# A change to a kernel

A Trainium2 kernel in raw Bass. Each change is traced through the code before it is run; then its result is given, and at the end why.

## The inputs

From the reference program:

~~~python
kernel_name = 'mk_xattn_ffn_d2_seqx_r8_34bc14'
~~~

The reference program's inputs, by name, type and shape:

~~~text
x: float32 [1, 1024, 128]
ctx_1024: float32 [1, 6404, 128]
mask_BxS2_ik0: int32 [1, 6404]
L0_xattn_Wq: float32 [128, 128]
L0_xattn_bq: float32 [128]
L0_xattn_Wk: float32 [128, 128]
L0_xattn_bk: float32 [128]
L0_xattn_Wv: float32 [128, 128]
L0_xattn_bv: float32 [128]
L0_ffn_norm_scale: float32 [128]
L0_ffn_wg: float32 [128, 16]
L0_ffn_bg: float32 [16]
L0_ffn_w1: float32 [16, 128, 256]
L0_ffn_b1: float32 [16, 256]
L0_ffn_w2: float32 [16, 128, 128]
L0_ffn_b2: float32 [16, 128]
L1_xattn_ln_l_w: float32 [128]
L1_xattn_ln_l_b: float32 [128]
L1_xattn_ln_c_w: float32 [128]
L1_xattn_ln_c_b: float32 [128]
L1_xattn_Wq: float32 [128, 1024]
L1_xattn_Wkv: float32 [128, 2048]
L1_xattn_Wo: float32 [1024, 128]
L1_xattn_bo: float32 [128]
L1_ffn_Wg: float32 [128, 8]
L1_ffn_We: float32 [8, 128, 128]
~~~

## The kernel

This version passes the check below. Parts that the changes do not touch are left out, as marked.

~~~python
import math
from contextlib import ExitStack
import concourse.bass as bass
from concourse import mybir
F32 = mybir.dt.float32
F16 = mybir.dt.float16
BF16 = mybir.dt.bfloat16
I32 = mybir.dt.int32
ALU = mybir.AluOpType
ACT = mybir.ActivationFunctionType
AX = mybir.AxisListType
P = 128
SQ = 1024
QT = SQ // P
SK = 6404
KT = -(-SK // P)
KC = -(-SK // 512)
KT4 = 4 * KC
KPAD = KT4 * P
LAST = SK - (KT - 1) * P
D = 128
H = 16
W0 = 8
QUADS = H // 4
D1 = 64
VW = 2 * D1 + 1
VW0 = 2 * W0 + 1
# ... lines 28 to 39 left out
SA = 16.0
SW = 256.0
SCORE = SA * SA
# ... lines 43 to 53 left out
C_ADD_K = C_NLOW_Q + 1
C_ADD_Q = C_ADD_K + 1
# ... lines 56 to 65 left out
PROJ = 3 * KC + 2
AHEAD = 3
def build(nc, x, ctx, ctx_t, mask, consts, mask_sel, w0, b0, bv0, norm_scale, wg0, bg0, ew0, b2,
          ln1, w1, wo, bo, wg1, we1, out):
    with ExitStack() as stack:
# ... lines 71 to 74 left out
        def sem(name):
            return stack.enter_context(nc.semaphore(name))
# ... lines 77 to 84 left out
        class Region:
            def __init__(self, of, at=0):
                self.of, self.at = of, at
            def take(self, n, dt=F32):
                words = n if dt in (F32, I32) else -(-n // 2)
                v = self.of[:, self.at:self.at + words]
                self.at += words
                return v if dt == F32 else v.bitcast(dt)
# ... lines 93 to 95 left out
        v0_at = r.at
        v0 = r.take(KT4 * H * (VW0 + 1), F16).rearrange("p (t h w) -> p t h w", h=H, w=VW0 + 1)
# ... lines 98 to 103 left out
        qz_at = r.at
        qz = r.take(H * SQ, F16).rearrange("p (h n) -> p h n", h=H)
        ks_at = r.at
        ks = r.take(QUADS * KPAD, F16).rearrange("p (g n) -> p g n", g=QUADS)
        assert r.at <= ARENA
# ... lines 109 to 113 left out
        yf = r.take(2 * 512).rearrange("p (b n) -> p b n", b=2)
        cbn = r.take(KT4 * 6).rearrange("p (t s) -> p t s", s=6)
        r = Region(arena, v0_at)
        mask_i = r.take(512, I32)[0:KC, :]
        msel_f = r.take(KC * P)[0:KC, :]
# ... lines 119 to 124 stand in the diff
        mp = probs[:, :, :].rearrange("p b n -> p (b n)")[:, 0:KC * H * 2].rearrange(
            "p (c h q) -> p c h q", h=H, q=2)
        r = Region(arena)
        mstage = r.take(COPIED * SQ, F16).rearrange("p (k n) -> p k n", k=COPIED)
        mtop = [r.take(COPIED * SQ, F16).rearrange("p (k n) -> p k n", k=COPIED) for _ in range(2)]
        maxsel = xhat[:, :, :].rearrange("p (b t) d -> p b t d", b=2)
        h0 = xhat
# ... lines 132 to 144 left out
        assert r.at <= W1_AT
        r = Region(arena, W1_AT)
        w1_hi = r.take(2 * H * P + H * D1, F16)
        w1_lo = r.take(2 * H * P + H * D1, F16)
        w1f_at = r.at
        w1f = r.take(2 * H * P + H * D1)
# ... lines 151 to 156 left out
        r = Region(arena, w1f_at + 2 * H * P + H * D1)
        lat_hi = r.take(SQ, F16)
        lat_lo = r.take(SQ, F16)
        q1_hi = r.take(2 * SQ, F16).rearrange("p (b n) -> p b n", b=2)
        q1_lo = r.take(2 * SQ, F16).rearrange("p (b n) -> p b n", b=2)
        v1b = r.take(KT4 * (VW + 1), F16).rearrange("p (t w) -> p t w", w=VW + 1)
        probs1 = [probs[:, 0, :], probs[:, 1, :], r.take(SQ), r.take(SQ)]
        proj_f = r.take(4 * 256).rearrange("p (b n) -> p b n", b=4)
        acc_f = r.take(QT * VW).rearrange("p (q w) -> p q w", w=VW)
        acc_s = r.take(QT * D1).rearrange("p (q w) -> p q w", w=D1)
# ... lines 167 to 169 left out
        k1 = r.take(2 * KPAD, F16).rearrange("p (b n) -> p b n", b=2)
# ... lines 171 to 173 left out
        v1 = [v1a, v1b]
# ... lines 175 to 191 left out
        mx = r.take(H * QT)
        rec = r.take(QT)
# ... lines 194 to 216 left out
        S = psum("S", [P, 2, SQ], F32)
        A = psum("A", [P, 4, 512], F32)
        S4 = S[:, :, :].rearrange("p b (c n) -> p (b c) n", n=512)
        T4 = A[:, :, :]
# ... lines 221 to 268 left out
        maxT_ready = sem("maxT_ready")
        maxT_read = sem("maxT_read")
        scores_ready = [sem("scores_ready0"), sem("scores_ready1")]
        exp_done = [sem("exp_done0"), sem("exp_done1")]
        clipped = sem("clipped")
# ... lines 274 to 280 stand in the diff
        head_done = sem("head_done")
        v1_last = sem("v1_last")
        w1_split = sem("w1_split")
        v1_const = sem("v1_const")
        proj_psum = sem("proj_psum")
        proj_hi = sem("proj_hi")
        proj_read = sem("proj_read")
        proj_done = sem("proj_done")
# ... lines 289 to 317 left out
        def _(sp):
# ... lines 319 to 323 left out
            sp.dma_start(c_raw[0:LAST, KT - 1, :], ctx[full:SK, :]).then_inc(ld_ctx, 16)
            sp.wait_ge(attn0_done, 1)
            for dst, src in ((b2s, b2), (nscale, norm_scale), (wg0s, wg0), (bg0s, bg0)):
                sp.dma_start(dst, src).then_inc(ld_ffn0, 16)
# ... lines 328 to 331 left out
            with sp.Fori(0, E0 // EWBUF - 1) as i:
# ... lines 333 to 336 left out
            for dst, src in ((wos, wo), (we1s, we1), (bo1, bo), (wg1s, wg1)):
                sp.dma_start(dst, src).then_inc(ld_end, 16)
# ... lines 339 to 342 left out
        def _(pool):
            steps = [0]
            def step(ins):
                steps[0] += 1
                ins.then_inc(pool_step, 1)
                pool.wait_ge(pool_step, steps[0])
            nc.gpsimd.memset(c_raw[:, KT - 1:KT4, :], 0.0).then_inc(raw_zeroed, 1)
            pool.sem_inc(cn_done, 2)
            def cn_low(c, b):
                n = bass.ds(512 * c, 512)
                pool.wait_ge(yf_ready, c + 3)
                pool.wait_ge(cn_done, c + 2)
                nc.gpsimd.tensor_tensor(cn_lo[:, n], yf[:, b, :], cn_hi[:, n], ALU.subtract).then_inc(cn_done, 1)
            with pool.Fori(0, KC // 2) as i:
                for b in range(2):
                    cn_low(2 * i + b, b)
            cn_low(KC - 1, 0)
            pool.wait_ge(w0_split, 2)
            nc.gpsimd.memset(v0[:, :, :, 2 * W0:VW0], 1.0).then_inc(v0_ones, 1)
            pool.wait_ge(ld_w1, 32)
# ... lines 363 to 369 stand in the diff
                nc.gpsimd.tensor_tensor(o, f, h, ALU.subtract).then_inc(proj_done, 1)
            def slots1(h, b, c, u, first=None, last=False):
                n = h * PROJ + 3 * c + (2 if first is None else first)
                flat = proj_f.rearrange("p b n -> p (b n)")
                if u < 2:
                    k = k1[D1:P, b, bass.ds(512 * c + 256 * u, 256)]
                    low(n + u, k, proj_f[D1:P, u, :], k)
                elif u == 2 and not last:
                    v = v1[b][:, bass.ds(4 * c, 4), :]
                    low(n + 2, v[:, :, 0:D1], proj_f[:, 2, :].rearrange("p (t w) -> p t w", w=D1), v[:, :, D1:2 * D1])
                elif u == 2:
                    v = v1[b][:, 4 * c:4 * c + 2, :]
                    pool.wait_ge(proj_done, n + 5)
# ... lines 383 to 389 stand in the diff
                elif first is not None:
                    q = slice(first * 512, first * 512 + 512)
                    low(n + 3, q1_lo[:, b, q], flat[:, 0:512], q1_hi[:, b, q])
            def output1(h):
                if isinstance(h, int) and h >= H - 2:
                    pool.wait_ge(proj_done, H * PROJ + 3)
                    pool.wait_ge(head_done, h + 1)
                else:
                    pool.wait_ge(proj_done, (h + 2) * PROJ + 8 + 3)
                pool.wait_ge(acc_copied, h + 1)
                nc.gpsimd.tensor_tensor(acc_s, acc_f[:, :, 0:D1], acc_f[:, :, D1:2 * D1], ALU.add)\
# ... lines 401 to 403 left out
                nc.gpsimd.tensor_tensor(o1[:, :, bass.ds(D1 * h, D1)], acc_s,
                                        rec.unsqueeze(2).to_broadcast([P, QT, D1]), ALU.mult).then_inc(head_done, 1)
            def projections1(h, b, out_head=None):
                for c in range(2):
                    for u in range(4):
                        slots1(h, b, c, u, c)
                if out_head is not None:
                    output1(out_head)
                with pool.Fori(2, KC - 1) as c:
                    for u in range(3):
                        if u == 0 and out_head is not None:
                            pool.wait_ge(head_done, out_head + 2)
# ... lines 416 to 422 stand in the diff
                projections1(2 * pair + 1, 1, 2 * pair - 1)
                projections1(2 * pair + 2, 0, 2 * pair)
            projections1(H - 1, 1, H - 3)
            output1(H - 2)
# ... lines 427 to 431 left out
        def _(act):
            for dst, src, s in ((w0f, w0, ld_w0), (b0s, b0, ld_b0), (bvs, bv0, ld_b0),
                                (mask_i, mask, ld_mask), (msel_f, mask_sel, ld_mask), (cT, ctx_t, ld_ctx_t)):
                act.dma_start(dst, src).then_inc(s, 16)
            act_sqrt(act, 1, xstd, xvar)
            act.wait_ge(hatT_ready, 1)
            nc.scalar.activation(xT_hi, S[:, 0, :], ACT.Copy, scale=SA).then_inc(hatT_copied, 1)
            act.wait_ge(ld_ctx_t, 16)
            for i in range(4):
                nc.scalar.activation(cT_hi[:, i * PIECE:(i + 1) * PIECE], cT[:, i * PIECE:(i + 1) * PIECE],
                                     ACT.Copy, scale=SA).then_inc(cT_hi_ready, 1)
            act_sqrt(act, 2, cstd, cvar)
            act.sem_inc(yf_ready, 2)
            def scaled(c, b):
                act.wait_ge(tr_done, c + 3)
                act.wait_ge(cn_done, c + 1)
                nc.scalar.activation(cn_hi[:, bass.ds(512 * c, 512)], S4[:, b, :], ACT.Identity, bias=ln1c[:, 3:4],
                                     scale=ln1c[:, 2:3])
                nc.scalar.activation(yf[:, b, :], S4[:, b, :], ACT.Identity, bias=ln1c[:, 3:4],
                                     scale=ln1c[:, 2:3]).then_inc(yf_ready, 1)
            with act.Fori(0, KC // 2) as i:
# ... lines 453 to 455 left out
            for g in range(QUADS):
# ... lines 457 to 459 left out
                nc.scalar.activation(probs[:, g % 2, :], S[:, g % 2, :], ACT.Identity, bias=qkcol[:, g:g + 1],
                                     scale=SA / (SA * SW * math.sqrt(W0))).then_inc(q0_f, 1)
            act.sem_inc(k0_f, 4)
            act.sem_inc(exp_done[0], 2)
            def attention0(C0, NC):
                with act.Fori(0, NC) as c:
                    for g in range(QUADS):
                        act.wait_ge(k0_psum, 4 * c + g + 1)
                        act.wait_ge(k0_done, 4 * c + g + 1)
                        nc.scalar.activation(kf[:, g, :], S4[:, g, :], ACT.Identity, bias=qkcol[:, QUADS + g:QUADS + g + 1],
                                             scale=1.0 / SW).then_inc(k0_f, 1)
                    for u in range(4):
                        act.wait_ge(v0_psum, 4 * c + u + 1)
                        nc.scalar.activation(v0[:, 4 * (C0 + c) + u, :, W0:2 * W0],
                                             T4[:, u, 0:D].rearrange("p (h w) -> p h w", w=W0),
                                             ACT.Copy, scale=1.0 / SW).then_inc(v0_hi, 1)
                nc.scalar.preload_act_table(ACT.Exp)
                act.sem_inc(mx_copied, COPIED)
                def copied(h, c, k, dst):
                    act.wait_ge(mx_psum, (h * NC + c) * 4 + k + 1)
                    nc.scalar.activation(dst[:, k, :], M4[k].rearrange("p m n -> p (m n)"), ACT.Copy,
                                         scale=1.0 / SCORE).then_inc(mx_copied, 1)
                with act.Fori(0, H // 2) as pair:
                    for a in range(2):
                        h = 2 * pair + a
                        act.wait_ge(mx_top, 2 * h + 2)
                        for k in range(COPIED):
                            copied(h, 0, k, mtop[a])
                        with act.Fori(1, NC) as c:
                            for k in range(COPIED):
# ... lines 490 to 502 stand in the diff
                attention0(KC - WINDOW, WINDOW)
            with act.Else():
                attention0(0, KC)
            act_sqrt(act, 3, xstd, xvar)
            act_sqrt(act, 4, xstd, xvar)
            act.wait_ge(hatT_ready, 2)
            nc.scalar.copy(fT, S[:, 0, :]).then_inc(hatT_copied, 1)
# ... lines 510 to 512 left out
            nc.scalar.copy(gT, S[0:E0, 0, :]).then_inc(gateT_copied, 1)
            nc.scalar.preload_act_table(ACT.Sigmoid)
            with act.Fori(0, E0 // EWBUF) as i:
                for b in range(EWBUF):
# ... lines 517 to 524 left out
                    act.wait_ge(a_ready, e + 1)
                    nc.scalar.activation(fsig[b % 2], fa[b % 2], ACT.Sigmoid, scale=ALPHA).then_inc(sig_ready, 1)
            act_sqrt(act, 5, xstd, xvar)
            act_sqrt(act, 6, xstd, xvar)
            act.wait_ge(hatT_ready, 3)
# ... lines 530 to 571 stand in the diff
                nc.scalar.activation(probs1[u % 4], S[:, u % 2, :], ACT.Exp, bias=shift1,
                                     scale=1.0 / (SCORE * math.sqrt(D1))).then_inc(exp_done[1], 1)
            def copy_sums(h):
                act.wait_ge(pv_done[1], (h + 1) * KT4 + 4)
                act.wait_ge(head_done, h + 1)
                for k in range(3):
                    q = slice(3 * k, min(3 * k + 3, QT))
                    w = (q.stop - q.start) * VW
                    last = nc.scalar.copy(acc_f[:, q, :], T4[:, k, 0:w].rearrange("p (q w) -> p q w", w=VW))
                last.then_inc(acc_copied, 1)
            def head1(h, hb, first_head=False, last_head=False):
                def chunk(c, first=None, last=False):
                    for u in range(4):
                        if first == 0 and u == 0 and not first_head:
                            copy_sums(h - 1)
                        if not last_head:
                            slots1(h + 1, 1 - hb, c, u, first, last)
                        if not (last and last_head and u >= 4 - AHEAD):
                            exp1(h * KT4 + 4 * c + u + AHEAD, u + AHEAD)
                chunk(0, 0)
                chunk(1, 1)
                with act.Fori(2, KC - 1) as c:
                    chunk(c)
# ... lines 595 to 608 stand in the diff
            head1(1, 1)
            with act.Fori(1, H // 2 - 1) as pair:
                for a in range(2):
                    head1(2 * pair + a, a)
            head1(H - 2, 0)
            head1(H - 1, 1, last_head=True)
            copy_sums(H - 1)
            for c in range(8):
                act.wait_ge(oT_ready, c + 1)
                nc.scalar.copy(oT[:, c, :], S[:, c % 2, :]).then_inc(oT_copied, 1)
            act_sqrt(act, 7, xstd, xvar)
            act.wait_ge(hatT_ready, 4)
            nc.scalar.copy(xT1, S[:, 0, :]).then_inc(hatT_copied, 1)
# ... lines 622 to 624 left out
        def _(pe):
            def transposes(n, src, dst):
                pe.wait_ge(hat_ready, n)
                for t in range(QT):
                    last = nc.tensor.transpose(dst[:, t * P:(t + 1) * P], src[:, t, :], ident)
# ... lines 630 to 637 left out
            pe.sem_inc(tr_done, 2)
# ... lines 639 to 644 left out
            with pe.Fori(0, KC // 2) as i:
# ... lines 646 to 666 left out
            def attention0(C0, NC):
# ... lines 668 to 685 left out
                pe.wait_ge(k0_done, 4 * NC + 4)
                pe.wait_ge(v0_done, 4 * NC + 4)
                with pe.Fori(0, H) as h:
                    with pe.Fori(0, NC) as c:
                        for k in range(4):
                            if k < COPIED:
                                pe.wait_ge(mx_copied, (h * NC + c) * COPIED + k + 1)
                            else:
                                pe.wait_ge(mx_read, h * NC + c + 1)
# ... lines 695 to 711 left out
                def pv0(g, u, h, t, a):
# ... lines 713 to 719 left out
                    last.then_inc(pv_done[0], 1)
                pe.sem_inc(pv_done[0], 4)
# ... lines 722 to 725 left out
                def quad0(quad, last_quad):
                    for j in range(4):
                        h = quad * 4 + j
                        def chunk(c, last):
                            for u in range(4):
# ... lines 731 to 736 left out
                                if not last and u == 0:
                                    pe.wait_ge(acc_zero, h + 1)
# ... lines 739 to 762 left out
            for t in range(QT):
                last = nc.tensor.matmul(T4[:, t // 4, (t % 4) * P:(t % 4 + 1) * P], gT[:, t * P:(t + 1) * P], b2s,
                                        start=True, stop=True)
            last.then_inc(b2_ready, 1)
            def expert_h(e, b, i):
                pe.wait_ge(ld_ew[b], 16 * i + 16)
                pe.wait_ge(h_read, e + 1)
                for ab in range(2):
                    for half in range(2):
                        n = slice(half * 512, half * 512 + 512)
# ... lines 773 to 775 left out
            def expert_y(e, b):
                pe.wait_ge(s_ready, e + 3)
                pe.wait_ge(y_added, e + 1)
                for t in range(QT):
                    last = nc.tensor.matmul(T4[:, t // 4, (t % 4) * P:(t % 4 + 1) * P], fs[:, t * P:(t + 1) * P],
# ... lines 781 to 783 left out
            with pe.Fori(0, E0 // EWBUF - 1) as i:
# ... lines 785 to 795 left out
            pe.wait_ge(hatT_copied, 5)
            pe.wait_ge(v1_const, 1)
            def free_bank(n, u, early):
                if not early:
                    pe.wait_ge(proj_read, n + 1)
# ... lines 801 to 807 stand in the diff
                k = bass.ds(512 * c + 256 * half, 256)
                split_product(bank[:, 0:256], wk1_hi[:, h, :], wk1_lo[:, h, :], cn_hi[:, k], cn_lo[:, k])\
                    .then_inc(proj_psum, 1)
            def v1_slot(h, n, c, last, early):
                bank = free_bank(n, 2, early)
                for u in range(3 if last else 4):
                    t = bass.ds(512 * c + P * u, P)
                    o = bank[:, u * D1:(u + 1) * D1]
                    nc.tensor.matmul(o, cn_hi[:, t], wv1_hi[:, h, :], start=(u == 0), stop=False, skip_group_check=True)
                    nc.tensor.matmul(o, cn_hi[:, t], wv1_lo[:, h, :], start=False, stop=False, skip_group_check=True)
                    end = nc.tensor.matmul(o, cn_lo[:, t], wv1_hi[:, h, :], start=False, stop=True,
                                           skip_group_check=True)
                end.then_inc(proj_psum, 1)
            def q1_slot(h, n, half, early):
                bank = free_bank(n, 3, early)
                k = slice(half * 512, half * 512 + 512)
                split_product(bank, wq1_hi[:, h, :], wq1_lo[:, h, :], lat_hi[:, k], lat_lo[:, k])\
                    .then_inc(proj_psum, 1)
            def slots1(h, c, u, first=None, last=False, early=False):
                n = h * PROJ + 3 * c + (2 if first is None else first)
                if u < 2:
                    k1_slot(h, n + u, c, u, early)
                elif u == 2:
                    v1_slot(h, n + 2, c, last, early)
                elif first is not None:
                    q1_slot(h, n + 3, first, early)
            def scores1(g, u, hb, t):
                pe.wait_ge(exp_done[1], g + 1)
                for half in range(2):
                    n = slice(half * 512, half * 512 + 512)
                    k = k1[:, hb, bass.ds(P * t, P)]
                    nc.tensor.matmul(S[:, u % 2, n], k, q1_hi[:, hb, n], start=True, stop=False)
                    last = nc.tensor.matmul(S[:, u % 2, n], k, q1_lo[:, hb, n], start=False, stop=True)
                last.then_inc(scores_ready[1], 1)
            def pv1(g, u, hb, t, first):
                pe.wait_ge(low_ready[1], g + 1)
                for q in range(QT):
                    at = (q % 3) * VW
                    o = T4[:, q // 3, at:at + VW]
                    nc.tensor.matmul(o, hi(probs1[u], q), v1[hb][:, t, 0:VW], start=(first and q % 3 == 0),
# ... lines 848 to 850 left out
                last.then_inc(pv_done[1], 1)
            def head1(h, hb, first_head=False, last_head=False):
                def chunk(c, first=None, last=False):
                    for u in range(4):
# ... lines 855 to 859 left out
                        elif not last_head:
                            pe.wait_ge(proj_done, (h + 1) * PROJ + 8 + 3)
                            scores1(h * KT4 + t + AHEAD, u + AHEAD, 1 - hb, u + AHEAD - 4)
                        if first == 0 and u == 0:
                            pe.wait_ge(proj_done, (h + 1) * PROJ + 3)
# ... lines 865 to 872 left out
            pe.sem_inc(pv_done[1], 4)
# ... lines 874 to 881 left out
            pe.wait_ge(proj_done, 8 + 3)
# ... lines 883 to 919 left out
        def _(dve):
            steps = [0]
            norms = [0]
            def step(ins):
                steps[0] += 1
                ins.then_inc(dve_step, 1)
                dve.wait_ge(dve_step, steps[0])
# ... lines 927 to 960 left out
            nc.vector.tensor_tensor(w0_lo, w0f, w0_hi, ALU.subtract).then_inc(w0_split, 1)
# ... lines 962 to 969 left out
            for i, scale in ((0, SA / math.sqrt(W0)), (1, SA)):
                c = slice(i * QUADS, (i + 1) * QUADS)
                add = cst[:, C_ADD_Q if i == 0 else C_ADD_K:][:, 0:1]
# ... lines 973 to 975 left out
            nc.vector.scalar_tensor_tensor(out=xT_lo, in0=S[:, 0, :], scalar=SA, in1=xT_hi, op0=ALU.mult,
                                           op1=ALU.subtract).then_inc(hatT_copied, 1)
# ... lines 978 to 997 left out
            dve.sem_inc(k0_done, 4)
            dve.sem_inc(v0_done, 4)
# ... lines 1000 to 1028 left out
            nc.vector.tensor_tensor(window[0:1, :], key, x_ok, ALU.mult).then_inc(window_ready, 1)
            def attention0(C0, NC):
                dve.wait_ge(cT_hi_ready, 4)
                n = slice(512 * C0, 512 * (C0 + NC))
                nc.vector.scalar_tensor_tensor(out=cT_lo[:, n], in0=cT[:, n], scalar=SA, in1=cT_hi[:, n],
                                               op0=ALU.mult, op1=ALU.subtract).then_inc(cT_hi_ready, 1)
                dve.wait_ge(cT_hi_ready, 5)
                with dve.Fori(0, NC) as c:
# ... lines 1037 to 1040 left out
                    for g in range(QUADS):
                        dve.wait_ge(k0_hi, 4 * c + g + 1)
                        nc.vector.scalar_tensor_tensor(out=ks[:, g, n], in0=ks[:, g, n], scalar=cst[:, C_NLOW_K:C_NLOW_K + 1],
                                                       in1=kf[:, g, :], op0=ALU.mult, op1=ALU.add).then_inc(k0_done, 1)
                    for u in range(4):
                        v = v0[:, 4 * (C0 + c) + u, :, :]
                        dve.wait_ge(v0_hi, 4 * c + u + 1)
                        nc.vector.scalar_tensor_tensor(out=v[:, :, 0:W0], in0=T4[:, u, 0:D].rearrange("p (h w) -> p h w", w=W0),
                                                       scalar=1.0 / SW, in1=v[:, :, W0:2 * W0], op0=ALU.mult,
                                                       op1=ALU.subtract).then_inc(v0_done, 1)
                dve.wait_ge(k0_done, 4 * NC + 4)
                step(nc.vector.memset(probs[:, :, :], -3.0e38))
                dve.sem_inc(mx_read, 1)
                dve.sem_inc(mx_folded, COPIED)
                dve.sem_inc(mx_top, 4)
                mxh = mx.rearrange("p (h q) -> p h q", q=QT)
                def direct(h, c):
                    dve.wait_ge(mx_psum, (h * NC + c) * 4 + COPIED + 1)
                    nc.vector.tensor_reduce(mp[:, c, h, :], M4[COPIED], AX.X, ALU.max).then_inc(mx_read, 1)
                with dve.Fori(0, H // 2) as pair:
                    for a in range(2):
                        h = 2 * pair + a
                        direct(h, 0)
                        with dve.Fori(1, NC) as c:
                            for k in range(COPIED):
                                n = (h * (NC - 1) + c - 1) * COPIED + k
                                dve.wait_ge(mx_copied, (h * NC + c) * COPIED + k + COPIED + 1)
# ... lines 1068 to 1071 left out
                        dve.wait_ge(mx_folded, (h + 1) * (NC - 1) * COPIED + COPIED)
# ... lines 1073 to 1078 left out
                dve.wait_ge(mx_read, NC * H + 1)
                dve.wait_ge(mx_top, 2 * H + 4)
                nc.vector.tensor_scalar(mxh[:, :, 0:2 * COPIED], mxh[:, :, 0:2 * COPIED], SCORE, None, ALU.mult)
                step(nc.vector.tensor_reduce(mxh[:, :, 2 * COPIED:], mp.rearrange("p c h q -> p h q c"), AX.X, ALU.max))
                step(nc.vector.memset(maxsel, 0.0))
                for n in range(8):
                    g, half = n // 2, n % 2
                    if n >= 2:
                        dve.wait_ge(maxT_ready, n - 1)
                    m = mx[:, 4 * g * QT:4 * (g + 1) * QT].rearrange("p (j q) -> p q j", j=4)[:, 4 * half:4 * half + 4, :]
                    nc.vector.tensor_scalar(maxsel[:, n % 2, :, MAX_ROW::32], m, -1.0 / SCORE, SHIFT0, ALU.mult, ALU.add)\
                        .then_inc(maxsel_ready, 1)
                    dve.wait_ge(maxT_ready, n + 1)
                    for j in range(4):
                        o = qz[:, 4 * g + j, half * 512:half * 512 + 512]
                        last = nc.vector.scalar_tensor_tensor(out=o, in0=S4[:, n % 4, :], scalar=rowsel(j), in1=o,
                                                              op0=ALU.mult, op1=ALU.add)
                    last.then_inc(maxT_read, 1)
                for a in range(2):
                    nc.vector.memset(T4[:, a, 0:QT * VW0], 0.0).then_inc(acc_zero, 1)
                def low0(g, u):
                    dve.wait_ge(exp_done[0], g + 3)
                    dve.wait_ge(pv_done[0], g + 3)
                    nc.vector.tensor_tensor(plow0[u % 2], probs0[u], probs0[u].bitcast(BF16)[:, 1::2], ALU.subtract)\
                        .then_inc(low_ready[0], 1)
# ... lines 1104 to 1131 stand in the diff
                head0(H - 1, 1, last_head=True)
            dve.wait_ge(window_ready, 1)
            counted = steps[0]
            with dve.If(dve.value_load(window[0:1, :], min_val=0, max_val=1) > 0):
                attention0(KC - WINDOW, WINDOW)
# ... lines 1137 to 1143 stand in the diff
            dve.wait_ge(attn0_done, 1)
            layer_norm(xres, xhat)
            row_stats(xhat)
            step(finish_stats(bst, stat[:, 0:QT], xmean, xvar))
            step(nc.vector.tensor_tensor(xmean, xmean, xmean, ALU.mult))
            rsqrt_var(nc.vector.tensor_tensor(xvar, xvar, xmean, ALU.add), xstd, xrstd)
            dve.wait_ge(ld_ffn0, 64)
            for t in range(QT):
                last = nc.vector.scalar_tensor_tensor(out=xn[:, t, :], in0=xhat[:, t, :], scalar=xrstd[:, t:t + 1],
                                                      in1=nscale, op0=ALU.mult, op1=ALU.mult)
            last.then_inc(hat_ready, 1)
            step(nc.vector.tensor_tensor(xres[:, :, :], xres[:, :, :], xhat[:, :, :], ALU.add))
            def ranks(src, n, rk, buf, k):
# ... lines 1157 to 1159 left out
                for t in range(QT):
                    of = src[:, t, :].unsqueeze(1).to_broadcast([P, n, n])
                    to = src[:, t, :].unsqueeze(2).to_broadcast([P, n, n])
# ... lines 1163 to 1165 left out
                for t in range(QT):
                    last = nc.vector.tensor_tensor(eq[:, t, :, :], eq[:, t, :, :], tri, ALU.mult)
                step(last)
                step(nc.vector.tensor_tensor(gt, gt, eq, ALU.add))
                step(nc.vector.tensor_reduce(rk, gt, AX.X, ALU.add))
                step(nc.vector.tensor_scalar(rk, rk, k - 0.5, None, ALU.is_lt))
            dve.wait_ge(logits_ready, 1)
            step(nc.vector.tensor_tensor(lg[:, :, :], T4[:, 2, 0:QT * E0].rearrange("p (t e) -> p t e", e=E0),
                                         bg0s.unsqueeze(1).to_broadcast([P, QT, E0]), ALU.add))
            ranks(lg, E0, rank, fab, TOP0)
            step(nc.vector.tensor_reduce(gmax, lg[:, :, :], AX.X, ALU.max))
            nc.vector.tensor_tensor(lg[:, :, :], lg[:, :, :], gmax.unsqueeze(2).to_broadcast([P, QT, E0]),
                                    ALU.subtract).then_inc(gmax_done, 1)
            dve.wait_ge(gexp_done, 1)
            step(nc.vector.tensor_tensor(gate[:, :, :], gate[:, :, :], rank[:, :, :], ALU.mult))
            step(nc.vector.tensor_reduce(gsum, gate[:, :, :], AX.X, ALU.add))
            step(nc.vector.reciprocal(grec, gsum))
            nc.vector.tensor_tensor(gate[:, :, :], gate[:, :, :], grec.unsqueeze(2).to_broadcast([P, QT, E0]),
                                    ALU.mult).then_inc(gates_ready, 1)
# ... lines 1185 to 1187 left out
            dve.sem_inc(h_read, 1)
            dve.sem_inc(y_added, 1)
            dve.sem_inc(s_ready, 2)
            dve.sem_inc(glu_done, 2)
# ... lines 1192 to 1196 left out
            def expert_s(e, b):
                dve.wait_ge(sig_ready, e + 1)
                nc.vector.tensor_tensor(fsig[b], fsig[b], fa[b], ALU.mult).then_inc(glu_done, 1)
                dve.wait_ge(glu_done, e + 3)
                dve.wait_ge(b_ready, e + 1)
                nc.vector.scalar_tensor_tensor(out=fs, in0=fb[b], scalar=1.0, in1=fsig[b], op0=ALU.add, op1=ALU.mult)\
                    .then_inc(s_ready, 1)
            def expert_add(e):
                dve.wait_ge(y_ready, e + 1)
                for t in range(QT):
                    last = nc.vector.scalar_tensor_tensor(out=xres[:, t, :], in0=y8[:, t, :],
                                                          scalar=gate[:, t, bass.ds(e, 1)], in1=xres[:, t, :],
                                                          op0=ALU.mult, op1=ALU.add)
# ... lines 1210 to 1215 left out
            with dve.Fori(1, E0 // 2) as i:
# ... lines 1217 to 1227 left out
            nc.vector.memset(v1[0][:, KT - 1:KT4, :], 0.0)
            step(nc.vector.memset(v1[1][:, KT - 1:KT4, :], 0.0))
            nc.vector.memset(shift1, SHIFT1)
            for b in range(2):
                nc.vector.memset(v1[b][:, 0:KT - 1, 2 * D1:VW], 1.0)
                last = nc.vector.memset(v1[b][0:LAST, KT - 1, 2 * D1:VW], 1.0)
            last.then_inc(v1_const, 1)
            dve.wait_ge(latf_ready, 1)
# ... lines 1236 to 1241 stand in the diff
                nc.vector.tensor_scalar(probs1[u % 4], probs1[u % 4], EXP_HI, EXP_LO, ALU.min, ALU.max)\
                    .then_inc(clipped, 1)
            def low1(g, u):
                dve.wait_ge(clipped, g + 1)
                dve.wait_ge(pv_done[1], g + 3)
                nc.vector.tensor_tensor(plow1[u % 2], probs1[u], probs1[u].bitcast(BF16)[:, 1::2], ALU.subtract)\
                    .then_inc(low_ready[1], 1)
            def head1(h, first_head=False, last_head=False):
                def chunk(c, last=False):
                    for u in range(4):
                        g = h * KT4 + 4 * c + u
                        if not (last and last_head and u == 3):
# ... lines 1254 to 1256 left out
                if not first_head:
                    reciprocals(h - 1)
                with dve.Fori(1, KC - 1) as c:
                    chunk(c)
                chunk(KC - 1, True)
            def reciprocals(h):
                dve.wait_ge(acc_copied, h + 1)
# ... lines 1264 to 1269 stand in the diff
                head1(h)
            head1(H - 1, last_head=True)
            reciprocals(H - 1)
            dve.wait_ge(proj_ready, 1)
            dve.wait_ge(ld_end, 64)
            step(nc.vector.tensor_tensor(xres[:, :, :], xres[:, :, :], y8, ALU.add))
            step(nc.vector.tensor_tensor(xres[:, :, :], xres[:, :, :], bo1.unsqueeze(1).to_broadcast([P, QT, D]),
                                         ALU.add))
            layer_norm(xres, xhat, hat_ready)
            dve.wait_ge(logits_ready, 2)
            step(nc.vector.tensor_copy(lg1[:, :, :], T4[:, 2, 0:QT * E1].rearrange("p (t e) -> p t e", e=E1)))
            step(nc.vector.tensor_reduce(gmax, lg1[:, :, :], AX.X, ALU.max))
            nc.vector.tensor_tensor(lg1[:, :, :], lg1[:, :, :], gmax.unsqueeze(2).to_broadcast([P, QT, E1]),
                                    ALU.subtract).then_inc(gmax_done, 1)
            dve.wait_ge(gexp_done, 2)
            for passes in range(2):
                step(nc.vector.tensor_reduce(gsum, gate1[:, :, :], AX.X, ALU.add))
                if passes == 1:
                    step(nc.vector.tensor_scalar(gsum, gsum, 1e-9, None, ALU.add))
                step(nc.vector.reciprocal(grec, gsum))
                step(nc.vector.tensor_tensor(gate1[:, :, :], gate1[:, :, :],
                                             grec.unsqueeze(2).to_broadcast([P, QT, E1]), ALU.mult))
                if passes == 0:
                    ranks(gate1, E1, rank1, probs[:, 0, :], TOP1)
                    step(nc.vector.tensor_tensor(gate1[:, :, :], gate1[:, :, :], rank1[:, :, :], ALU.mult))
            for t in range(QT):
                dve.wait_ge(ex1_ready, t + 1)
                for e in range(E1):
                    last = nc.vector.scalar_tensor_tensor(
                        out=xres[:, t, :], in0=S[:, t % 2, e * P:(e + 1) * P], scalar=gate1[:, t, e:e + 1],
                        in1=xres[:, t, :], op0=ALU.mult, op1=ALU.add)
# ... lines 1301 to 1304 left out
            nc.vector.memset(rec, 0.0).then_inc(out_ready, 1)
# ... lines 1306 to 1380 left out
~~~

## The check

Each version is built for the chip and then run in the instruction-level simulator with its race detector on. The run must end, and the outputs must be finite and agree with the reference within bounds. A version can fail by a data race, a semaphore race, a deadlock, NaN or inf, wrong values, a read of memory that it has not written, or a refusal by the build. The simulator fills memory that was never written with NaN and refuses most reads of bytes that still belong to an earlier tile.

## Change 1, to the kernel above

~~~diff
--- before.py
+++ after.py
@@ -119,6 +119,8 @@
         r = Region(arena)
         probs0 = [probs[:, 0, :], probs[:, 1, :], r.take(SQ), r.take(SQ)]
         plow0 = [r.take(SQ, F16), r.take(SQ, F16)]
+        sums0 = r.take(H * QT * VW0)
+        assert r.at <= v0_at
         w0f = probs[:, :, :].rearrange("p b n -> p (b n)")[:, 0:2 * 512 + D]
         kf = probs[:, :, :].rearrange("p b (c n) -> p (b c) n", n=512)
         qtmp = xhat[:, 0:4, :].rearrange("p t d -> p (t d)").bitcast(F16)
@@ -274,7 +276,7 @@
         low_ready = [sem("low_ready0"), sem("low_ready1")]
         pv_done = [sem("pv_done0"), sem("pv_done1")]
         acc_zero = sem("acc_zero")
-        acc_read = sem("acc_read")
+        sums0_copied = sem("sums0_copied")
         acc_copied = sem("acc_copied")
         acc_rec = sem("acc_rec")
         acc_summed = sem("acc_summed")
@@ -363,7 +365,6 @@
             step(nc.gpsimd.tensor_scalar(w1f, w1f, SW, None, ALU.mult))
             step(nc.gpsimd.tensor_copy(w1_hi, w1f))
             nc.gpsimd.tensor_tensor(w1_lo, w1f, w1_hi, ALU.subtract).then_inc(w1_split, 1)
-            pool.sem_inc(proj_done, 3)
             def low(n, o, f, h):
                 pool.wait_ge(proj_done, n + 3)
                 pool.wait_ge(proj_read, n + 2)
@@ -383,7 +384,7 @@
                     pool.wait_ge(proj_read, n + 4)
                     nc.gpsimd.tensor_tensor(v[:, :, 0:D1], proj_f[:, 2, 0:2 * D1].rearrange("p (t w) -> p t w", w=D1),
                                             v[:, :, D1:2 * D1], ALU.subtract).then_inc(v1_last, 1)
-                    pool.wait_ge(v1_last, h + 1)
+                    pool.wait_ge(v1_last, h)
                     v = v1[b][0:LAST, 4 * c + 2, :]
                     nc.gpsimd.tensor_tensor(v[:, 0:D1], proj_f[0:LAST, 2, 2 * D1:3 * D1], v[:, D1:2 * D1],
                                             ALU.subtract).then_inc(proj_done, 1)
@@ -416,7 +417,6 @@
                         slots1(h, b, c, u)
                 for u in range(3):
                     slots1(h, b, KC - 1, u, last=True)
-            projections1(0, 0)
             projections1(1, 1)
             projections1(2, 0, 0)
             with pool.Fori(1, H // 2 - 1) as pair:
@@ -490,13 +490,29 @@
                                 act.wait_ge(mx_folded, (h * (NC - 1) + c - 1) * COPIED + k + 1)
                                 copied(h, c, k, mstage)
                 act.wait_ge(maxT_read, 8)
-                with act.Fori(0, NC * H) as n:
+                def exps0(h, c):
                     for u in range(4):
-                        g = 4 * n + u
+                        g = 4 * (h * NC + c) + u
                         act.wait_ge(scores_ready[0], g + 1)
                         act.wait_ge(pv_done[0], g + 1)
                         nc.scalar.activation(probs0[u], S[:, u % 2, :], ACT.Exp, scale=1.0 / SCORE)\
                             .then_inc(exp_done[0], 1)
+                def copy_sums0(h, a):
+                    act.wait_ge(pv_done[0], (h + 1) * (4 * NC) + 4)
+                    nc.scalar.copy(sums0[:, bass.ds(QT * VW0 * h, QT * VW0)], T4[:, a, 0:QT * VW0])\
+                        .then_inc(sums0_copied, 1)
+                def head0(h, a, last_head=False):
+                    with act.Fori(1, NC) as c:
+                        exps0(h, c)
+                    if not last_head:
+                        exps0(h + 1, 0)
+                    copy_sums0(h, a)
+                exps0(0, 0)
+                with act.Fori(0, H // 2 - 1) as pair:
+                    for a in range(2):
+                        head0(2 * pair + a, a)
+                head0(H - 2, 0)
+                head0(H - 1, 1, last_head=True)
             act.wait_ge(q0_done, QUADS)
             act.wait_ge(window_ready, 1)
             with act.If(act.value_load(window[0:1, :], min_val=0, max_val=1) > 0):
@@ -530,42 +546,40 @@
             nc.scalar.activation(probs[:, 0, :], S[:, 0, :], ACT.Identity, bias=ln1c[:, 1:2],
                                  scale=ln1c[:, 0:1]).then_inc(latf_ready, 1)
             nc.scalar.preload_act_table(ACT.Exp)
-            def evacuate(n, out_hi, scale, width, at, bank, rows=P):
+            def evacuate(n, out_hi, scale, width, at):
                 act.wait_ge(proj_psum, n + 1)
-                src = T4[0:rows, bank, 0:width]
-                f = proj_f[0:rows, :, :].rearrange("p b n -> p (b n)")[:, at:at + width]
+                src = T4[:, 3, 0:width]
+                f = proj_f.rearrange("p b n -> p (b n)")[:, at:at + width]
                 nc.scalar.activation(out_hi, src if len(out_hi.shape) == 2 else src.rearrange(
                     "p (t w) -> p t w", w=D1), ACT.Copy, scale=scale).then_inc(proj_hi, 1)
                 nc.scalar.activation(f, src, ACT.Copy, scale=scale).then_inc(proj_read, 1)
-            def k1_slot(n, c, half, b, bank):
+            def k1_slot(n, c, half, b):
                 act.wait_ge(proj_done, n + 3 - half)
-                evacuate(n, k1[:, b, bass.ds(512 * c + 256 * half, 256)], 1.0 / SW, 256, 256 * half,
-                         bank)
-            def v1_slot(n, c, b, last, bank):
+                evacuate(n, k1[:, b, bass.ds(512 * c + 256 * half, 256)], 1.0 / SW, 256, 256 * half)
+            def v1_slot(n, c, b, last):
                 act.wait_ge(proj_done, n + 1)
                 if not last:
-                    evacuate(n, v1[b][:, bass.ds(4 * c, 4), D1:2 * D1], 1.0 / SW, 4 * D1, 512, bank)
+                    evacuate(n, v1[b][:, bass.ds(4 * c, 4), D1:2 * D1], 1.0 / SW, 4 * D1, 512)
                     return
                 act.wait_ge(proj_psum, n + 1)
                 o = v1[b]
-                nc.scalar.activation(o[:, 4 * c:4 * c + 2, D1:2 * D1], T4[:, bank, 0:2 * D1].rearrange(
+                nc.scalar.activation(o[:, 4 * c:4 * c + 2, D1:2 * D1], T4[:, 3, 0:2 * D1].rearrange(
                     "p (t w) -> p t w", w=D1), ACT.Copy, scale=1.0 / SW)
-                nc.scalar.activation(o[0:LAST, 4 * c + 2, D1:2 * D1], T4[0:LAST, bank, 2 * D1:3 * D1], ACT.Copy,
+                nc.scalar.activation(o[0:LAST, 4 * c + 2, D1:2 * D1], T4[0:LAST, 3, 2 * D1:3 * D1], ACT.Copy,
                                      scale=1.0 / SW).then_inc(proj_hi, 1)
-                nc.scalar.activation(proj_f[:, 2, 0:3 * D1], T4[:, bank, 0:3 * D1], ACT.Copy,
+                nc.scalar.activation(proj_f[:, 2, 0:3 * D1], T4[:, 3, 0:3 * D1], ACT.Copy,
                                      scale=1.0 / SW).then_inc(proj_read, 1)
-            def q1_slot(n, half, b, bank):
+            def q1_slot(n, half, b):
                 act.wait_ge(proj_done, n + 3)
-                evacuate(n, q1_hi[:, b, half * 512:half * 512 + 512], 1.0 / SW, 512, 0, bank)
-            def slots1(h, b, c, u, first=None, last=False, early=False):
+                evacuate(n, q1_hi[:, b, half * 512:half * 512 + 512], 1.0 / SW, 512, 0)
+            def slots1(h, b, c, u, first=None, last=False):
                 n = h * PROJ + 3 * c + (2 if first is None else first)
-                bank = 3 - u if early else 3
                 if u < 2:
-                    k1_slot(n + u, c, u, b, bank)
+                    k1_slot(n + u, c, u, b)
                 elif u == 2:
-                    v1_slot(n + 2, c, b, last, bank)
+                    v1_slot(n + 2, c, b, last)
                 elif first is not None:
-                    q1_slot(n + 3, first, b, bank)
+                    q1_slot(n + 3, first, b)
             def exp1(g, u):
                 act.wait_ge(scores_ready[1], g + 1)
                 act.wait_ge(pv_done[1], g + 1)
@@ -595,14 +609,34 @@
                 chunk(KC - 1, last=True)
             act.sem_inc(exp_done[1], 2)
             act.wait_ge(v1_const, 1)
+            def early1(c, u, first=None, last=False):
+                n = 3 * c + (2 if first is None else first) + u
+                src = T4[:, 3 - u, :]
+                k = k1[:, 0, bass.ds(512 * c + 256 * (u % 2), 256)]
+                tiles = slice(4 * c, 4 * c + 2) if last else bass.ds(4 * c, 4)
+                v = v1[0][:, tiles, :]
+                act.wait_ge(proj_psum, n + 1)
+                if u < 2:
+                    end = nc.scalar.activation(k, src[:, 0:256], ACT.Copy, scale=1.0 / SW)
+                elif u == 2:
+                    w = (2 if last else 4) * D1
+                    end = nc.scalar.activation(v[:, :, D1:2 * D1], src[:, 0:w].rearrange("p (t w) -> p t w", w=D1), ACT.Copy,
+                                               scale=1.0 / SW)
+                    if last:
+                        v = v1[0][0:LAST, 4 * c + 2, :]
+                        end = nc.scalar.activation(v[:, D1:2 * D1], src[0:LAST, w:w + D1], ACT.Copy, scale=1.0 / SW)
+                else:
+                    q = slice(first * 512, first * 512 + 512)
+                    end = nc.scalar.activation(q1_hi[:, 0, q], src, ACT.Copy, scale=1.0 / SW)
+                end.then_inc(proj_hi, 1)
             for c in range(2):
                 for u in range(4):
-                    slots1(0, 0, c, u, c, early=True)
+                    early1(c, u, c)
             with act.Fori(2, KC - 1) as c:
                 for u in range(3):
-                    slots1(0, 0, c, u, early=True)
+                    early1(c, u)
             for u in range(3):
-                slots1(0, 0, KC - 1, u, last=True, early=True)
+                early1(KC - 1, u, last=True)
             for u in range(AHEAD):
                 exp1(u, u)
             head1(0, 0, first_head=True)
@@ -801,7 +835,7 @@
                 elif isinstance(n, int) and n < 3:
                     pe.wait_ge(proj_read, 1)
                 else:
-                    pe.wait_ge(proj_read, n - 1)
+                    pe.wait_ge(proj_done, n + 1)
                 return T4[:, 3 - u if early else 3, :]
             def k1_slot(h, n, c, half, early):
                 bank = free_bank(n, half, early)
@@ -1104,28 +1138,19 @@
                 def lows0(h, c):
                     for u in range(4):
                         low0(4 * (h * NC + c) + u, u)
-                def output0(h, a):
-                    acc = T4[:, a, 0:QT * VW0].rearrange("p (q w) -> p q w", w=VW0)
-                    o = h0[:, :, bass.ds(W0 * h, W0)]
-                    dve.wait_ge(pv_done[0], (h + 1) * (4 * NC) + 4)
-                    dve.wait_ge(acc_read, 5 * h + 1)
-                    nc.vector.tensor_scalar(rec, acc[:, :, 2 * W0], SA, None, ALU.mult).then_inc(acc_read, 1)
-                    nc.vector.tensor_copy(o, acc[:, :, 0:W0]).then_inc(acc_read, 1)
-                    dve.wait_ge(acc_read, 5 * h + 3)
-                    nc.vector.reciprocal(rec, rec).then_inc(acc_read, 1)
-                    nc.vector.tensor_tensor(o, acc[:, :, W0:2 * W0], o, ALU.add).then_inc(acc_read, 1)
-                    dve.wait_ge(acc_read, 5 * h + 5)
-                    nc.vector.tensor_tensor(o, o, rec.unsqueeze(2).to_broadcast([P, QT, W0]), ALU.mult).then_inc(acc_read, 1)
-                    nc.vector.memset(T4[:, a, 0:QT * VW0], 0.0).then_inc(acc_zero, 1)
-                def head0(h, a, last_head=False):
-                    with dve.Fori(1, NC) as c:
+                def head0(h, a, first_head=False, last_head=False):
+                    lows0(h, 1)
+                    if not first_head:
+                        dve.wait_ge(sums0_copied, h)
+                        nc.vector.memset(T4[:, 1 - a, 0:QT * VW0], 0.0).then_inc(acc_zero, 1)
+                    with dve.Fori(2, NC) as c:
                         lows0(h, c)
                     if not last_head:
                         lows0(h + 1, 0)
-                    output0(h, a)
-                dve.sem_inc(acc_read, 1)
                 lows0(0, 0)
-                with dve.Fori(0, H // 2 - 1) as pair:
+                head0(0, 0, first_head=True)
+                head0(1, 1)
+                with dve.Fori(1, H // 2 - 1) as pair:
                     for a in range(2):
                         head0(2 * pair + a, a)
                 head0(H - 2, 0)
@@ -1137,7 +1162,14 @@
             steps[0] = counted
             with dve.Else():
                 attention0(0, KC)
-            dve.wait_ge(acc_read, 5 * H + 1)
+            dve.wait_ge(sums0_copied, H)
+            sums = sums0.rearrange("p (h q w) -> p h q w", q=QT, w=VW0)
+            rec0 = mx.rearrange("p (h q) -> p h q", q=QT)
+            o0 = h0.rearrange("p q (h w) -> p h q w", w=W0)
+            nc.vector.tensor_tensor(o0, sums[:, :, :, 0:W0], sums[:, :, :, W0:2 * W0], ALU.add)
+            step(nc.vector.tensor_scalar(rec0, sums[:, :, :, 2 * W0], SA, None, ALU.mult))
+            step(nc.vector.reciprocal(mx, mx))
+            step(nc.vector.tensor_tensor(o0, o0, rec0.unsqueeze(3).to_broadcast([P, H, QT, W0]), ALU.mult))
             step(nc.vector.tensor_tensor(xres[:, :, :], xres[:, :, :], h0[:, :, :], ALU.add))
             nc.vector.tensor_tensor(xres[:, :, :], xres[:, :, :], bvs.unsqueeze(1).to_broadcast([P, QT, D]), ALU.add)\
                 .then_inc(attn0_done, 1)
@@ -1236,6 +1268,7 @@
             step(nc.vector.tensor_copy(lat_hi, probs[:, 0, :]))
             nc.vector.tensor_tensor(lat_lo, probs[:, 0, :], lat_hi, ALU.subtract).then_inc(hatT_copied, 2)
             dve.sem_inc(proj_read, 1)
+            dve.sem_inc(proj_done, 3)
             dve.sem_inc(head_done, 1)
             def clip(g, u):
                 dve.wait_ge(exp_done[1], g + 3)
@@ -1264,6 +1297,38 @@
                 nc.vector.tensor_scalar(rec, acc_f[:, :, 2 * D1], SA, None, ALU.mult).then_inc(acc_rec, 1)
                 dve.wait_ge(acc_rec, 2 * h + 1)
                 nc.vector.reciprocal(rec, rec).then_inc(acc_rec, 1)
+            def early1(c, u, first=None, last=False):
+                n = 3 * c + (2 if first is None else first) + u
+                src = T4[:, 3 - u, :]
+                k = k1[D1:P, 0, bass.ds(512 * c + 256 * (u % 2), 256)]
+                tiles = slice(4 * c, 4 * c + 2) if last else bass.ds(4 * c, 4)
+                v = v1[0][:, tiles, :]
+                dve.wait_ge(proj_hi, n + 1)
+                if u < 2:
+                    end = nc.vector.scalar_tensor_tensor(out=k, in0=src[D1:P, 0:256], scalar=1.0 / SW, in1=k,
+                                                         op0=ALU.mult, op1=ALU.subtract)
+                elif u == 2:
+                    w = (2 if last else 4) * D1
+                    end = nc.vector.scalar_tensor_tensor(out=v[:, :, 0:D1], in0=src[:, 0:w].rearrange("p (t w) -> p t w", w=D1), scalar=1.0 / SW, in1=v[:, :, D1:2 * D1],
+                                                         op0=ALU.mult, op1=ALU.subtract)
+                    if last:
+                        v = v1[0][0:LAST, 4 * c + 2, :]
+                        end = nc.vector.scalar_tensor_tensor(out=v[:, 0:D1], in0=src[0:LAST, w:w + D1], scalar=1.0 / SW, in1=v[:, D1:2 * D1],
+                                                         op0=ALU.mult, op1=ALU.subtract)
+                else:
+                    q = slice(first * 512, first * 512 + 512)
+                    end = nc.vector.scalar_tensor_tensor(out=q1_lo[:, 0, q], in0=src, scalar=1.0 / SW, in1=q1_hi[:, 0, q],
+                                                         op0=ALU.mult, op1=ALU.subtract)
+                end.then_inc(proj_done, 1)
+            for c in range(2):
+                for u in range(4):
+                    early1(c, u, c)
+            with dve.Fori(2, KC - 1) as c:
+                for u in range(3):
+                    early1(c, u)
+            for u in range(3):
+                early1(KC - 1, u, last=True)
+            dve.sem_inc(proj_read, PROJ)
             clip(0, 0)
             head1(0, first_head=True)
             with dve.Fori(1, H - 1) as h:
~~~

### Trace

1. Hunks in diff order.
 - Arena: `sums0`, H·QT·VW0 = 2176 words, with an assert.
 - `acc_read` becomes `sums0_copied`.
 - Pool: the `proj_done` seed of 3 goes, the `v1_last` wait becomes `h`, and `projections1(0, 0)` goes.
 - ACT: `exps0`, `copy_sums0` and `head0` replace one flat loop. The early bank argument goes, and `early1` does head 0.
 - PE: `free_bank` early waits `proj_done >= n + 1`.
 - DVE: `output0` becomes a memset inside `head0`, with one batched normalise at the end. `proj_done` is seeded, DVE `early1` is added, then `sem_inc(proj_read, PROJ)`.

2. Constants: KT = 51, KC = 13, KT4 = 52, LAST = 4, PROJ = 41, VW0 = 17, COPIED = 3 (four M4 entries, `M4[COPIED]` direct).

3. Space for `sums0`. `probs0` takes 2·1024 words and `plow0` 2·512, so `sums0` is words 3072..5247. `mstage` and `mtop` end at 4608, so it overlaps `mtop[1]` and 640 words beyond. `mtop` belongs to the max phase, and ACT passes `maxT_read >= 8`, posted by DVE after that phase, before any copy. What fills 4608..5247 is in omitted lines; the assert bounds it below `v0`.

4. Accumulator protocol. Two memsets seed `acc_zero` at 2; PE head h wants h+1. DVE `head0(1, 1)` waits `sums0_copied >= 1`, clears bank 0 and makes 3, which head 2 needs. A middle trip, h = 8, a = 0: it waits for 8 copies (heads 0..7), clears bank 1 and gives 10, which head 9 needs, and head 9 uses bank 1. The last, h = 15, clears bank 0 and reaches 17. The old total was 18, but PE asks at most 16. Calls cover 0, 1, pairs 1..6 (2..13), 14 and 15: all sixteen.

5. Could the ACT copy close a cycle? `copy_sums0(h, a)` waits `pv_done >= (h+1)*4*NC + 4`, every PV of head h. Just before it, `exps0(h+1, 0)` with u = 3 waits `pv_done >= 4*NC*(h+1) + 4`, the same value. For every head but the last, the copy therefore adds no new wait. DVE posts `lows0(h+1, 0)` before waiting for that copy, and PE's next bank was zeroed one head earlier. No cycle. Copy, memset and running PV use different banks, or are ordered by `sums0_copied` and `acc_zero`.

6. Final normalise. `wait_ge(sums0_copied, H)` is met by 16 copies in either branch. `o0` is partition plus (h, q, w), three free dimensions; the Trainium skill gives the tensor_tensor layout as three 3-D patterns, beside a separate channel count, so this fits. The sum is followed by a stepped scalar op, a stepped reciprocal and a stepped multiply. `mx` is written from `sums` before the reciprocal reads it, and its earlier readers are DVE ops long waited on. `rec0` has index (h, q), matching `o0`. Whether `h0.rearrange` on the tensor itself works is not shown by other lines, which slice first.

7. Early slot numbers: c = 0 gives n = 0..3, c = 1 gives 4..7, c = 2 gives 8..10, c = 12 gives 38..40. PE for n >= 3 needs `proj_done >= n + 1`. With the seed of 3 that means slots 0..n-3 are done. The bank 3-u repeats at distance 4 (n = 4 after 0) or 3 (11 after 8), so the earlier user is done. DVE's increment follows `proj_hi >= n + 1`, so ACT's read is over too.

8. Arithmetic of DVE `early1`. It forms src/SW minus the fp16 high part. For k it writes partitions 64..127 after ACT wrote all 128, the same halves Pool wrote. One input is PSUM and one SBUF, legal for VectorE. The last v slot does tiles 48, 49, then rows 0..3 of tile 50 from columns 128..191, agreeing with `v1_slot` of three tiles. ACT waits `v1_const` before writing over the zeroed tile.

9. Counts handed to head 1. `proj_done` is 3 + 41 = 44 and `proj_read` is 1 + 41 = 42. Pool's first `low(41, ...)` wants 44 and 43; the 43rd is ACT's slot 41. ACT's `k1_slot(41)` wants 44. `v1_last` after head h is h after its increment, matching the new wait. PE scores need 11, slots 0..7, including both q1 halves. All meet.

10. Is `dve.sem_inc(proj_read, PROJ)` a safe release? PE's slot 41 writes bank 3 after `proj_read >= 42`. DVE's slot 38 read bank 3. The Trainium skill's PSUM page says a sequencer-only increment may fire while the engine's earlier instruction is in flight. Early PE slot 40 proves only slots 0..37 done. The ordering wait is `pe.wait_ge(proj_done, (h + 1) * PROJ + 3)` = 44 in `chunk` at first == 0, u == 0. If slot 41 is issued after that line, slot 38 is ordered.

11. Where `slots1` stands in PE's `chunk` is in omitted lines on either side of that wait. The printed ACT order, slots before `exp1`, hints that it may come first but decides nothing. This is the one access the printed lines do not fully close.

12. Increment ordering for the same semaphore. ACT's slot-41 `proj_read` increment needs PE's slot 41, which needs the DVE's +41, so no wait can be met by the wrong one. Early waits on `proj_read` are only >= 1, from the DVE seed. Pool waits on no value below 44 of `proj_done`, so the move of the seed to DVE is harmless.

13. Weighing. Accumulator hand-off, bank reuse, counts, shapes and arithmetic close. The riskiest new access is PE's slot 41 on bank 3 against DVE's slot-38 read. The printed `proj_done` wait for 44 closes it if it precedes the slot; otherwise a data race is the likeliest failure. The forecast leans to a pass with that reservation.

Verdict before the run: it passes the check (chance of passing: 63 in 100).

### Result

The version failed with a data race.

~~~text
PsumBankConflict: PSUM bank conflict (core 0): PE WRITE(A) and the earlier DVE READ(A) both use PSUM bank 7, partitions 64-95, and nothing orders them: the earlier instruction is DVE instruction #1186 and engine PE is only synchronized with DVE instructions through #1185.
Prior Instruction I-15987 : DVE TensorScalarPtr wait:S[proj_hi]>=39 out=[dt.float16@arena_set+5124096:[[79968, 64], [1, 256]]] in=[dt.float32@A_set+132608:[[2048, 64], [1, 256]], 0.00390625, dt.float16@arena_set+5124096:[[79968, 64], [1, 256]]] op0=AluOpType.mult reverse0=False op1=AluOpType.subtract reverse1=False apply_transpose=False is_tensor_scalar_addr=False is_scalar_tensor_tensor=True is_tensor_tensor_scan=False negate_second_output=False  update:S[proj_done]++1
Current Instruction I-9518 :  PE Matmult wait:S[proj_read]>=42 out=[dt.float32@A_set+1536:[[2048, 128], [1, 256]]] in=[dt.float16@cn_hi_set:[[6656, 128], [1, 256]], dt.float16@arena_set+36608:[[79968, 128], [1, 128]]] start_tensor_calc=True stop_tensor_calc=False tile_size=(128, 128) tile_position=(0, 0) 
~~~

## Trying a fix

Steps 10 and 11 located it: DVE #1186, slot 38 (`proj_hi` >= 39), still reads `A` bank 3, reported as PSUM bank 7, when PE's slot 41 passes `proj_read` >= 42. `dve.sem_inc(proj_read, PROJ)` must therefore follow a wait for `proj_done` at 44.

~~~diff
--- before.py
+++ after.py
@@ -1329,4 +1329,5 @@
             for u in range(3):
                 early1(KC - 1, u, last=True)
+            dve.wait_ge(proj_done, PROJ + 3)
             dve.sem_inc(proj_read, PROJ)
             clip(0, 0)
~~~

The seed of 3 and 41 completed `early1` slots make exactly 44, all from DVE, so the wait cannot depend on a later engine. PE's `proj_read` >= 42 then covers the reads of slots 38, 39 and 40. Pool's further `proj_done` increments come after its own wait for 44, so they cannot meet this wait early. The remaining risk is a second fault in head 1 or the left-out lines. Chance of passing: 88 in 100.

The patched version passed the check.

The run confirms the added wait on `proj_done`; the patched version was not run on a chip. It cures the fault and keeps the whole change. DVE now waits for its last early slots before `clip(0, 0)`. The cause's "must therefore follow" is too strong: a PE wait for `proj_done` at 44 before slot 41 would order the same reads. No other printed place needs mending.

## Why change 1 failed

The rule is in the Trainium skill's PSUM page: an increment on a sequencer instruction, with no covering wait or explicit drain before it, is no completion signal for earlier engine instructions. Before the change, each `proj_read` increment of the early slots rode on the ACT activation that read the bank, so its count proved finished reads.

A chip is exposed too: the page says PSUM does not arbitrate, and a collision raises an error and corrupts reads. How often the window is hit there is not run.

The trace in hindsight. Step 10 found the place and cited the right rule, and step 11 admitted it was not closed, yet step 13 said "The printed `proj_done` wait for 44 closes it if it precedes the slot" and leaned to a pass. That condition was assumed in the kernel's favour: the pass rested wholly on where an unprinted line stands. The printed ACT order, `slots1` before `exp1`, pointed against the wait coming first.

Step 9's "All meet" checked values only, not what reaching 42 proves about the reads. Step 12 asked only whether a wait could be met by the wrong increment, not whether the DVE's own increment stood for finished work.

Step 2's constants and step 7's slot numbers recount correctly.

To carry over. To check when a bulk standalone increment replaces per-instruction increments as the release of a buffer, such as a PSUM bank: the last reads of that buffer must be covered, for example because the issuing engine waits on a completion count or executes an explicit drain before the increment, or because the next writer waits on such a count before the write.
